# A change to a kernel

A Trainium2 kernel in Tile. Each change is traced through the code before it is run; then its result is given, and at the end why.

## The inputs

From the reference program:

~~~python
kernel_name = 'mk_xattn_seq_d1_seqx_r2_4a6faf'
~~~

The reference program's inputs, by name, type and shape:

~~~text
x: float32 [2, 2048, 512]
ctx_1024: float32 [2, 77, 512]
L0_xattn_enc_in_w: float32 [1536, 512]
L0_xattn_enc_in_b: float32 [1536]
L0_xattn_enc_out_w: float32 [512, 512]
L0_xattn_enc_out_b: float32 [512]
L0_xattn_enc_ff1_w: float32 [2048, 512]
L0_xattn_enc_ff1_b: float32 [2048]
L0_xattn_enc_ff2_w: float32 [512, 2048]
L0_xattn_enc_ff2_b: float32 [512]
L0_xattn_enc_n1_s: float32 [512]
L0_xattn_enc_n1_b: float32 [512]
L0_xattn_enc_n2_s: float32 [512]
L0_xattn_enc_n2_b: float32 [512]
L0_xattn_enc_rel: float32 [256, 16]
L0_xattn_dec_sa_in_w: float32 [1536, 512]
L0_xattn_dec_sa_in_b: float32 [1536]
L0_xattn_dec_sa_out_w: float32 [512, 512]
L0_xattn_dec_sa_out_b: float32 [512]
L0_xattn_dec_ca_in_w: float32 [1536, 512]
L0_xattn_dec_ca_in_b: float32 [1536]
L0_xattn_dec_ca_out_w: float32 [512, 512]
L0_xattn_dec_ca_out_b: float32 [512]
L0_xattn_dec_ff1_w: float32 [2048, 512]
L0_xattn_dec_ff1_b: float32 [2048]
L0_xattn_dec_ff2_w: float32 [512, 2048]
L0_xattn_dec_ff2_b: float32 [512]
L0_xattn_dec_n1_s: float32 [512]
L0_xattn_dec_n1_b: float32 [512]
L0_xattn_dec_n2_s: float32 [512]
L0_xattn_dec_n2_b: float32 [512]
L0_xattn_dec_n3_s: float32 [512]
L0_xattn_dec_n3_b: float32 [512]
L0_xattn_dec_rel_self: float32 [256, 16]
L0_xattn_dec_rel_cross: float32 [256, 16]
~~~

## The kernel

This version passes the check below. Parts that the changes do not touch are left out, as marked.

~~~python
import math
from contextlib import ExitStack
import concourse.bass as bass
import concourse.tile as tile
from concourse import mybir
from concourse.bass import ts
# ... lines 7 to 12 stand in the diff
PSUM = bass.MemoryType.PSUM
DRAM = bass.MemoryType.DRAM
P = 128
B, T, S, D = 2, 2048, 77, 512
H, HD, DFF = 16, 32, 2048
NC = D // P
NF = DFF // P
HC = P // HD
MB = 512
NMB = T // MB
TB = MB // P
EPS = 1e-6
SCALE = 1.0 / math.sqrt(HD)
NEG = -1e30
LOWEST = -3.0e38
_VECS = [
    ("enc_n1_s", D), ("enc_n1_b", D), ("enc_n2_s", D), ("enc_n2_b", D),
    ("dec_n1_s", D), ("dec_n1_b", D), ("dec_n2_s", D), ("dec_n2_b", D),
    ("dec_n3_s", D), ("dec_n3_b", D),
    ("enc_in_b", 3 * D), ("dec_sa_in_b", 3 * D), ("dec_ca_in_b", 3 * D),
    ("enc_ff1_b", DFF), ("dec_ff1_b", DFF),
]
_COL, NVEC = {}, 0
for _n, _w in _VECS:
    _COL[_n] = NVEC
    NVEC += _w // P
_ROWS = ["enc_bv", "enc_out_b", "enc_ff2_b", "sa_bv", "dec_sa_out_b", "ca_bv", "dec_ca_out_b", "dec_ff2_b"]
# ... lines 40 to 45 stand in the diff
    x, src = ins["x"], ins["ctx_1024"]
    out_rows = out.rearrange("b (m t p) d -> b m p t d", p=P, t=TB)
    x_rows = x.rearrange("b (m t p) d -> b m p t d", p=P, t=TB)
    def wchunk(name, c0, n=D):
        return ins[name][:, c0 : c0 + n].rearrange("(c p) o -> p c o", p=P)
    const = ctx.enter_context(tc.tile_pool(name="const", bufs=1))
    dram = ctx.enter_context(tc.tile_pool(name="dram", bufs=1, space=DRAM))
    ident = const.tile([P, P], F32, name="ident")
    make_identity(nc, ident)
    mhalf = const.tile([P, TB], F32, name="mhalf")
    qbias = const.tile([P, NC], F32, name="qbias")
    nc.gpsimd.memset(mhalf, -0.5)
    vecs = const.tile([P, NVEC], F32, name="vecs")
    ckT_d = dram.tile([P, NC, B * S], F32, name="ckT_d")
    cv_d = dram.tile([S, B, D], F32, name="cv_d")
    def vec(name, i):
        c = _COL[name] + i
        return vecs[:, c : c + 1]
    def row_into(t, name):
        i = _ROWS.index(name)
        nc.sync.dma_start(t, ins["rows"][i : i + 1, :].to_broadcast([P, D]))
    tz = [dram.tile([H, RB + 1, LT], F32, name=f"tz{m}", tag=f"tz{m}") for m in (0, 2)]
    tz.insert(1, None)
    tzg = [dram.tile([P + 1, LT], F32, name=f"tzg{g}", tag=f"tzg{g}") for g in range(NC)]
    def make_bias(m, rel, v):
        nc.vector.memset(v[:, m, :], 0.0)
        nc.vector.tensor_scalar(v[:, m, P : P + NREL], rel[:, m, :], rel[:, m, 0:1], None, ALU.subtract)
        nc.sync.dma_start(tz[m][:, :RB, :], v[:, m : m + 1, :].to_broadcast([H, RB, LT]))
    def self_load(rel):
        for r in range(HC):
            table = ins["rel"][1].rearrange("(g r) u -> r g u", r=HC)[r : r + 1, :, :P]
            nc.sync.dma_start(rel[r * RB : (r + 1) * RB], table.to_broadcast([RB, NC, P]))
    def self_bias(rel, v, g):
        nc.vector.tensor_scalar(v[:, g, P : 2 * P], rel[:, g, :], rel[:, g, 0:1], None, ALU.subtract)
        nc.sync.dma_start(tzg[g][:P, :], v[:, g, :])
    def bias_tile(dst, m, nq, nk, off, h0=0, step=1):
        flat = tz[m].rearrange("h b t -> h (b t)")[h0::step]
        for r0 in range(0, nq, RB):
            n = min(RB, nq - r0)
            o = off - r0
            skew = flat[:, o : o + RB * (LT - 1)].rearrange("h (b u) -> b h u", u=LT - 1)
# ... lines 87 to 104 left out
    y1 = [
        [dram.tile([P, TB, D], F32, name=f"y1_{b}_{m}", tag=f"y1_{b}_{m}") for m in range(NMB)]
# ... lines 107 to 109 left out
    with (
        tc.tile_pool(name="ac", bufs=1) as ac,
        tc.tile_pool(name="asb", bufs=1) as sb,
        tc.tile_pool(name="asm", bufs=3) as sm,
        tc.tile_pool(name="aps", bufs=1, space=PSUM) as ps,
        tc.manual_schedule(),
    ):
        kT = ac.tile([P, NC, T], F32, name="kT")
# ... lines 118 to 122 left out
        pts_all = ac.tile([P, 8, HC * P], F32, name="pts")
# ... lines 124 to 127 left out
        count = {"bank": 0, "banks": 7, "pts": 0, "oT": 0, "mm": 0}
        def bank():
            i = count["bank"] % count["banks"]
            count["bank"] += 1
            return psum[:, i, :]
        def in_turn(what, tile):
            i = count[what] % tile.shape[1]
            count[what] += 1
            return tile[:, i, :]
        def rows4(r):
            return slice(r * HD, (r + 1) * HD)
        nTs, qTs, ots, sums_of = {}, {}, {}, {}
        wbig, xs, xr = {}, {}, {}
        def small_w(c0, name="dec_sa_in_wT"):
            w = sb.tile([P, NC, P], F32, name="wqk", tag="wqk", bufs=2)
            nc.sync.dma_start(w, wchunk(name, c0, P))
            return w
        def big_w(kind, b, m):
            if wbig.get("is") != (kind, b, m):
# ... lines 147 to 152 left out
        def q_job(b, m, g):
            def run(w):
                mm = bank()
                for c in range(NC):
                    nc.tensor.matmul(mm, w[:, c, :], nTs[b, m][:, c, :], start=(c == 0), stop=(c == NC - 1))
                q = sb.tile([P, MB], F32, name="q", tag="q", bufs=3)
                nc.vector.tensor_scalar(q, mm, vec("dec_sa_in_b", g), SCALE, ALU.add, ALU.mult)
                qTs[b, m, g] = q
            return lambda: small_w(g * P), run, True
        def k_job(b, m, g):
            def run(w):
                mm = bank()
                for c in range(NC):
                    nc.tensor.matmul(mm, w[:, c, :], nTs[b, m][:, c, :], start=(c == 0), stop=(c == NC - 1))
                d, bi = kT[:, g, ts(m, MB)], vec("dec_sa_in_b", NC + g)
# ... lines 168 to 172 left out
        def v_job(b, m, t):
            def run(w):
                mm = bank()
# ... lines 176 to 181 left out
        def out_job(b, m, t):
            def run(w):
                x1 = xr.pop((b, m, t))
                mm = bank()
# ... lines 186 to 192 left out
        def residual_load(b, m, t, place=None):
            x1 = sb.tile([P, D], F32, name="xr", tag="xr", bufs=2) if place is None else place
# ... lines 195 to 202 left out
        def norm_load(b, m, t, place=None):
            x1 = sb.tile([P, D], F32, name="xt", tag="xt", bufs=2) if place is None else place
            nc.sync.dma_start(x1, x_rows[b, m, :, t, :])
            xs[b, m, t] = x1
        def norm_stats(b, m, t):
            x1 = xs[b, m, t]
            st = sm.tile([P, 6], F32, name="bnst", tag="bnst")
            mv = sm.tile([P, 2], F32, name="bnmv", tag="bnmv")
            nc.vector.bn_stats(st, x1)
            nc.vector.bn_aggr(mv, st)
            rs = sm.tile([P, 2], F32, name="rstd", tag="rstd")
# ... lines 214 to 216 left out
        def norm_center(b, m, t):
            x1, mv, rs = xs[b, m, t]
            xs[b, m, t] = x1
            engine = nc.gpsimd if (b, m) != (0, 0) else nc.vector
            engine.tensor_scalar(x1, x1, mv[:, 0:1], rs[:, 1:2], ALU.subtract, ALU.mult)
        def norm_turn(b, m, t, apart=False):
            xn = xs.pop((b, m, t))
# ... lines 224 to 226 left out
            pts = [bank()] * NC
            if apart:
                pts[0] = bank()
            for c in range(NC):
                nc.tensor.transpose(pts[c][:, ts(c, P)], xn[:, ts(c, P)], ident)
            for c in range(NC):
                d, pt = nT[:, c, ts(t, P)], pts[c]
# ... lines 234 to 238 left out
        def pieces(i):
# ... lines 240 to 244 left out
            out, k0 = [], 0
            for s in sizes:
                out.append((k0, s))
                k0 += s
            return out
        units = [(b, m, g, t) for b in range(B) for m in range(NMB) for g in range(NC) for t in range(TB)]
        stream = [(n, k0, kn) for n, u in enumerate(units) for k0, kn in pieces(u[1] * TB + u[3])]
        state = {}
        biases = {}
        def load_bias(b, m, g):
            bi = sb.tile([P, HC, 2 * P], F32, name="bias", tag="bias", bufs=2)
            flat = tzg[g].rearrange("a t -> (a t)")
            for r0 in range(0, P, RB):
                o = P - 1 - r0
                heads = flat[o : o + P * LT].rearrange("(h x) -> h x", x=RB * LT)
                skew = heads[:, : RB * (LT - 1)].rearrange("h (b u) -> b h u", u=LT - 1)
                nc.sync.dma_start(bi[r0 : r0 + RB], skew[:, :, : 2 * P])
            biases[b, m, g] = bi
        def probabilities(n):
            w = (units[n][1] + 1) * MB
            at = END - HC * w if n % 2 else 0
            return [pp[:, at + r * w : at + (r + 1) * w] for r in range(HC)]
        late_exps = []
        def exps(k):
            for _ in range(min(k, len(late_exps))):
                late_exps.pop(0)[1]()
        def scores(n, k0, kn):
            b, m, g, t = units[n]
            i = m * TB + t
# ... lines 274 to 280 stand in the diff
                if t == 0:
                    sums_of[b, m, g] = sm.tile([P, TB, HC], F32, name="sums", tag="sums")
            st = state[n]
            last = k0 + kn == i + 1
            q = qTs[b, m, g]
            banks = [bank() for _ in range(HC)]
            for r in range(HC):
                nc.tensor.matmul(
                    banks[r][:, : kn * P], q[rows4(r), ts(t, P)], kT[rows4(r), g, k0 * P : (k0 + kn) * P],
                    start=True, stop=True,
                )
            far = max(0, kn - 2) if last else kn
            col = st["col"]
            for r in range(HC):
                p, s, c = st["p"][r], banks[r], col
                if far:
                    nc.vector.tensor_scalar(
                        p[:, k0 * P : (k0 + far) * P], s[:, : far * P], 1.0, None, ALU.mult, ALU.max,
                        accum_out=st["mx"][:, r, c : c + 1],
                    )
                    c += 1
                if last:
                    w = (kn - far) * P
                    nc.vector.tensor_tensor_reduce(
                        p[:, (i + 1) * P - w : (i + 1) * P], s[:, far * P : kn * P],
                        biases[b, m, g][:, r, 2 * P - w :], 1.0, LOWEST, ALU.add, ALU.max,
                        accum_out=st["mx"][:, r, c : c + 1],
                    )
                    c += 1
            st["col"] = c
            if not last:
                return
            nc.vector.tensor_reduce(st["nm"], st["mx"][:, :, :c], AX.X, ALU.max, negate=True)
            for r in range(HC):
                p, nm, to = st["p"][r][:, : (i + 1) * P], st["nm"][:, r : r + 1], sums_of[b, m, g][:, t, r : r + 1]
                def run(p=p, nm=nm, to=to):
                    nc.scalar.activation(p, p, AF.Exp, bias=nm, accum_out=to)
                if m:
# ... lines 319 to 326 stand in the diff
                ks = range(k0, k0 + kn)
                if first:
                    loads += [[(n, k, r) for k in ks] for r in range(HC)]
                else:
                    loads += [[(n, k, r) for r in range(HC)] for k in ks]
            for o, load in enumerate(loads):
                pt = bank()
                pts = in_turn("pts", pts_all).rearrange("p (x q) -> p x q", q=P)
                for x, (n, k, r) in enumerate(load):
# ... lines 336 to 342 stand in the diff
                if o == min(3, len(loads) - 1):
                    exps(1)
            exps(1)
        def values(n, k0, kn):
            b, m, g, t = units[n]
            i = m * TB + t
            for k in range(k0, k0 + kn):
                ot = psum[:, 7, :].rearrange("p (t q) -> p t q", q=P)
                for r in range(HC):
                    nc.tensor.matmul(
                        ot[rows4(r), t, :], vv[:, k, ts(g * HC + r, HD)], got.pop((n, k, r)),
                        start=(k == 0), stop=(k == i),
                    )
# ... lines 356 to 369 stand in the diff
                nc.sync.dma_start(d[:, :, a, :].rearrange("r t q -> t r q"), rt[ts(a, RB), :])
            yield
            rb = sm.tile([P, TB, HC, HD], F32, name="rirows", tag="rirows", bufs=1).rearrange("p t r d -> p (t r d)")
            rows = d[:, :TB].rearrange("r t a q -> r (t a q)")
            for r in range(HC):
                nc.sync.dma_start(rb[rows4(r), :], rows[r : r + 1, :].to_broadcast([HD, MB]))
            yield
# ... lines 377 to 383 stand in the diff
            yield
            rb = bank()
            flat = rows.rearrange("p t r d -> p (t r d)")
            for t in range(TB):
                nc.tensor.transpose(rb[:, ts(t, P)], flat[:, ts(t, P)], ident)
            nc.vector.tensor_tensor(ots[b, m, g], rb, ots[b, m, g], ALU.mult)
            yield
        def encoder():
            NS = B * S
            at = [HC * MB * 2]
            def area(width, parts=P, n=None):
                o = at[0] if n is None else n
                if n is None:
                    at[0] += width
                return pp[:parts, o : o + width]
            def chunks(a):
                return a.rearrange("p (c n) -> p c n", c=NC)
            nTa = chunks(area(NC * NS))
            o0 = at[0]
            qTa, kTa, oTa = chunks(area(NC * NS)), chunks(area(NC * NS)), chunks(area(NC * NS))
            vva = area(B * D, S).rearrange("p (b d) -> p b d", b=B)
            eba = area(H * S, S).rearrange("p (h k) -> p h k", h=H)
            pra = [area(H * S, S), area(H * S, S, 2 * HC * MB - 2048)]
            row = area(D, S)
# ... lines 408 to 417 left out
            def load_row(name):
                i = _ROWS.index(name)
                nc.sync.dma_start(row, ins["rows"][i : i + 1, :].to_broadcast([S, D]))
# ... lines 421 to 424 left out
            def stats():
                for b in range(B):
                    st = sm.tile([P, 6], F32, name="bnst", tag="bnst")
                    mv = sm.tile([P, 2], F32, name="emv", tag="emv", bufs=2)
                    nc.vector.bn_stats(st[:S], e[:, b, :])
                    nc.vector.bn_aggr(mv[:S], st[:S])
                    rs = sm.tile([P, 2], F32, name="ers", tag="ers", bufs=2)
# ... lines 432 to 434 left out
            def center(b):
                mv, rs = keep.pop(("norm", b))
                xn = pra[0][:, ts(b, D)]
                nc.vector.tensor_scalar(xn, e[:, b, :], mv[:S, 0:1], rs[:S, 1:2], ALU.subtract, ALU.mult)
                return xn
            def turned(b, xn, n=None):
                pt = bank()
                for c in range(NC):
                    nc.tensor.transpose(pt[:, ts(c, P)][:, :S], xn[:, ts(c, P)], ident[:S, :S])
# ... lines 444 to 446 left out
                        nc.vector.tensor_copy(d, s)
                    else:
                        nc.vector.tensor_scalar(d, s, vec(f"enc_{n}_s", c), vec(f"enc_{n}_b", c), ALU.mult, ALU.add)
            def project(w, done, f0=0):
                for o in range(NC):
                    mm = bank()
                    for c in range(NC):
                        nc.tensor.matmul(
                            mm[:, :NS], w[:, c, ts(o, P)], nTa[:, c, :], start=(c == 0), stop=(c == NC - 1)
                        )
                    done(f0 + o, mm[:, :NS])
            def rows_of(xT, f0, b, w, add, dst):
                mm = bank()
                for c in range(NC):
                    nc.tensor.matmul(
                        mm[:S, :], xT[:, f0 + c, ts(b, S)], w[:, c, :], start=(c == 0), stop=(c == NC - 1)
                    )
                nc.vector.tensor_tensor(dst, mm[:S, :], add, ALU.add)
            def score(b):
                banks = [bank() for _ in range(HC)]
                for g in range(NC):
                    for r in range(HC):
                        nc.tensor.matmul(
                            banks[r][:S, ts(g, S)], qTa[rows4(r), g, ts(b, S)], kTa[rows4(r), g, ts(b, S)],
# ... lines 471 to 477 stand in the diff
                    nc.vector.tensor_tensor(pr[:, r], s, by_r[:, r], ALU.add)
                nc.vector.tensor_reduce(mx[:S], pr, AX.X, ALU.max)
                nc.gpsimd.tensor_tensor(
                    pr, pr, mx[:S, :, :, None].to_broadcast([S, HC, NC, S]), ALU.subtract
                )
            def exp(b):
# ... lines 484 to 490 stand in the diff
            def turn_p(b):
                pr = pra[b].rearrange("p (r g k) -> p r g k", r=HC, g=NC)
                for g in range(NC):
                    pt = bank()
                    for r in range(HC):
                        nc.tensor.transpose(pt[:S, ts(r, S)], pr[:, r, g, :], ident[:S, :S])
                    nc.vector.tensor_copy(ptsa[:, ts(g, HC * S)], pt[:S, : HC * S])
            def times_v(b):
                ot = bank()
                for g in range(NC):
                    for r in range(HC):
                        h = g * HC + r
                        nc.tensor.matmul(
                            ot[rows4(r), ts(g, S)], vva[:, b, ts(h, HD)], ptsa[:, h * S : (h + 1) * S],
                            start=True, stop=True,
                        )
                nc.vector.tensor_copy(oTa[:, :, ts(b, S)], ot[:, : NC * S].rearrange("p (g k) -> p g k", k=S))
            def relu(f, mm):
                nc.vector.tensor_scalar(hTa[:, f, :], mm, vec("enc_ff1_b", f), 0.0, ALU.add, ALU.max)
            def add_row():
                for b in range(B):
                    nc.gpsimd.tensor_tensor(e[:, b, :], e[:, b, :], row, ALU.add)
            nc.sync.dma_start(e, src.rearrange("b s d -> s b d"))
            def stage():
# ... lines 515 to 521 left out
            yield lambda: [turned(b, keep.pop(b), "n1") for b in range(B)]
# ... lines 523 to 570 left out
            yield lambda: [turned(b, keep.pop(b), "n2") for b in range(B)]
            def first(i):
# ... lines 573 to 577 left out
            for i in range(NC):
                yield lambda i=i: first(i)
            def second(i):
                for o in range(NC):
                    mm = bank()[:, :NS]
# ... lines 583 to 591 left out
            yield lambda: [turned(b, e[:, b, :]) for b in range(B)]
# ... lines 593 to 601 left out
        def norm_stages(y, n, row, place, done):
            keep = {}
            def stats():
                st = sm.tile([P, 6], F32, name="bnst", tag="bnst")
                mv = sm.tile([P, 2], F32, name="cmv", tag="cmv", bufs=4)
                rs = sm.tile([P, 3], F32, name="crs", tag="crs", bufs=4)
# ... lines 608 to 619 left out
            def turned():
                xn, pt, dst = keep["xn"], bank(), done()
                for c in range(NC):
                    nc.tensor.transpose(pt[:, ts(c, P)], xn[:, ts(c, P)], ident)
# ... lines 624 to 626 left out
            return stats, center, turned, add
        def q_group(o, w, nT, dst):
            mm = bank()
# ... lines 630 to 632 left out
        def attend_stages(q, kTc, v, y, biased, pr, pts, place, w_o, bi=None):
# ... lines 634 to 636 left out
            def score():
                mx = sm.tile([P, NC, HC], F32, name="cmx", tag="cmx", bufs=3)
                banks = [bank() for _ in range(HC)]
                for g in range(NC):
                    for r in range(HC):
                        nc.tensor.matmul(
                            banks[r][:, ts(g, S)], q(g)[rows4(r)], kTc[rows4(r), g, :], start=True, stop=True
                        )
                for r in range(HC):
                    s = banks[r][:, : NC * S].rearrange("p (g k) -> p g k", k=S)
# ... lines 647 to 650 left out
                    nc.vector.tensor_reduce(mx[:, :, r], s, AX.X, ALU.max)
                    nc.vector.tensor_tensor(d, s, mx[:, :, r, None].to_broadcast([P, NC, S]), ALU.subtract)
            def exp():
                nc.scalar.activation(pr, pr, AF.Exp)
            def sums():
                su = sm.tile([P, H], F32, name="csu", tag="csu", bufs=2)
                ri = sm.tile([P, H], F32, name="cri", tag="cri", bufs=2)
                nc.vector.tensor_reduce(su, prh, AX.X, ALU.add)
                nc.vector.reciprocal(ri, su)
                keep["ri"] = ri
            def normalize():
                ri = keep["ri"]
                nc.gpsimd.tensor_tensor(prh, prh, ri[:, :, None].to_broadcast([P, H, S]), ALU.mult)
            def turned():
                for g in range(NC):
                    pt = bank()
                    for r in range(HC):
                        nc.tensor.transpose(pt[:S, ts(r, P)], prh[:, g * HC + r, :], ident)
                    nc.scalar.copy(pts(g), pt[:S, :])
            def times_v():
                ot = bank()
                for g in range(NC):
                    for r in range(HC):
                        h = g * HC + r
                        nc.tensor.matmul(
                            ot[rows4(r), ts(g, P)], v[:, ts(h, HD)], pts(g)[:, ts(r, P)], start=True, stop=True
                        )
                keep["oT"], keep["bank"] = place(), ot
                nc.scalar.copy(keep["oT"], ot)
            def out():
                mm, oT = bank(), keep["oT"]
# ... lines 682 to 684 left out
            return score, exp, sums, normalize, turned, times_v, out, keep
        def first_cross():
# ... lines 687 to 692 left out
            prs = [pp[:, o + 4096 + i * H * S : o + 4096 + (i + 1) * H * S] for i in range(2)]
            o += 4096 + 2 * H * S
# ... lines 695 to 700 left out
            rows = {"dec_ca_out_b": kT[:, 0, 3 * MB :], "dec_ff2_b": kT[:, 3, 3 * MB :]}
            oT, xn = kT[:, 1, 3 * MB :], kT[:, 2, 3 * MB :]
            def pts(g):
                return kT[:S, g, 2 * MB : 3 * MB]
            def loads():
                for t in range(TB):
                    nc.sync.dma_start(ys[t], y1[0][0][:, t, :])
                for n, row in rows.items():
                    i = _ROWS.index(n)
                    nc.sync.dma_start(row, ins["rows"][i : i + 1, :].to_broadcast([P, D]))
# ... lines 711 to 717 left out
            at(0, loads)
            at(5, more_loads)
            for t in range(TB):
                y = lambda t=t: ys[t]
                fs = norm_stages(
                    y, "n2", rows["dec_ca_out_b"], lambda: xn, lambda t=t: nT[:, :, ts(t, P)]
# ... lines 724 to 728 left out
            for t in range(TB):
                y = lambda t=t: ys[t]
                fs = attend_stages(
                    lambda g, t=t: qT[:, g, ts(t, P)], kTc, vc, y, t < 2, prs[t % 2], pts, lambda: oT, wo
# ... lines 733 to 735 left out
                fs = norm_stages(y, "n3", rows["dec_ff2_b"], lambda: xn, lambda: slab)
# ... lines 737 to 743 left out
        blocks = [(b, m) for b in range(B) for m in range(NMB)]
        NU = NC * TB
        jobs = {n: [] for n in range(-1, len(units) + NU)}
        light = {n: [] for n in range(-1, len(units) + NU)}
        ahead = {n: [] for n in range(-1, len(units) + NU)}
        late = {n: [] for n in light}
        for x, (b, m) in enumerate(blocks):
            u = x * NU
            first = m == 0
            jobs[max(u - 5, -1)].append(q_job(b, m, 0))
            jobs[max(u - 4, -1)].append(k_job(b, m, 0))
            jobs[(u + 1 if first else u - 3 + (x == 1)) if x else -1].append(v_job(b, m, 0))
            jobs[(u + 2 if first else u - 2 + (x == 1)) if x else 1].append(v_job(b, m, 1))
            jobs[u + 3 if first else u + 1].append(v_job(b, m, 2))
            jobs[u + 4 if first else u + 2].append(v_job(b, m, 3))
# ... lines 759 to 763 left out
            for t in range(TB):
                end = x == len(blocks) - 1
                jobs[u + NU + (2 if end else 7) + t].append(out_job(b, m, t))
                if not end:
                    light[u + NU + 6 + t].append(lambda b=b, m=m, t=t: residual(b, m, t))
                elif t < 2:
                    light[u + NU - 1].append(lambda b=b, m=m, t=t: residual(b, m, t))
                if x:
                    light[u - NU + 5 + t].append(lambda b=b, m=m, t=t: norm_load(b, m, t))
                    ahead[u - NU + 6 + t].append(lambda b=b, m=m, t=t: norm_stats(b, m, t))
                    ahead[u - NU + 6 + t].append(lambda b=b, m=m, t=t: norm_center(b, m, t))
                    light[u - NU + 7 + t].append(lambda b=b, m=m, t=t: norm_turn(b, m, t))
            for g in range(NC):
                apart = not (x == len(blocks) - 1 and g >= NC - 2)
                d = spread(b, m, g) if apart else divide(b, m, g)
                for k in range(4 if apart else 2):
                    light[u + g * TB + TB + k].append(lambda d=d: next(d, None))
                at = u + g * TB - 3
                light[max(at, -1)].append(lambda b=b, m=m, g=g: load_bias(b, m, g))
        for t in range(TB):
            norm_load(0, 0, t, {2: pp[:, :D], 3: pp[:, 10624 : 10624 + D]}.get(t))
            if t == 0:
                nc.sync.dma_start(vecs, ins["vecs"])
        relg = kT[:, 1, MB : 2 * MB].rearrange("p (g u) -> p g u", u=P)
        vg = kT[:, 0, MB:].rearrange("p (g u) -> p g u", u=LT)
# ... lines 789 to 791 left out
        def load_next():
            while len(loaded) < min(len(queue), ran[0] + (5 if ran[0] < 4 else 3)):
# ... lines 794 to 799 left out
        v = pp[:H, 13056 : 13056 + 3 * LT].rearrange("h (m u) -> h m u", u=LT)
        nc.gpsimd.memset(vg[:, :, :P], 0.0)
        nc.gpsimd.memset(vg[:, :, 2 * P :], NEG)
        rel = pp[:H, 12288 : 12288 + 3 * NREL].rearrange("h (m u) -> h m u", u=NREL)
        nc.sync.dma_start(rel, ins["rel"].rearrange("m h u -> h m u"))
        def warm(k):
            idle = bank()
            for _ in range(k):
                nc.tensor.transpose(idle[:, :P], ident, ident)
        idle = bank()
        for _ in range(11):
            nc.tensor.matmul(idle[:, :P], ident, ident, start=True, stop=True)
        for t in range(TB + 2):
            if t < TB:
                norm_stats(0, 0, t)
            if 1 <= t <= TB:
                norm_center(0, 0, t - 1)
            if t == 2:
                self_bias(relg, vg, 0)
                load_next()
                row_into(bv, "sa_bv")
            if t >= 2:
                norm_turn(0, 0, t - 2, apart=True)
                warm(6)
        for n, stage in enumerate(encoder()):
            if n == 13:
                light[n + 1].append(stage)
            else:
                late[n + (n >= 10)].append(stage)
        light[-1].append(lambda: row_into(bo, "dec_sa_out_b"))
        light[0].append(lambda: [self_bias(relg, vg, g) for g in range(1, NC)])
        light[1].append(lambda: make_bias(0, rel, v))
        light[6].append(lambda: make_bias(2, rel, v))
        def slot(n):
            for f in light[n]:
                f()
            for _, run, _ in jobs[n]:
                load_next()
                run(loaded[ran[0]])
                ran[0] += 1
            for f in late[n]:
                f()
            if n == 5:
                load_next()
        for r, fs in first_cross().items():
            light[len(units) // 2 + 1 + r] += fs
        hT = kT.rearrange("p c (f n) -> p (c f) n", n=MB)
        vflat = vv.rearrange("p a d -> p (a d)")
        low, high = pp[:, : END // 2], pp[:, END // 2 :]
        nT2 = high[:, : NC * MB].rearrange("p (c n) -> p c n", n=MB)
        oflat = oT_all.rearrange("p a q -> p (a q)")
        prs = [oflat[:, : H * S], pts_all[:, 5:8, :].rearrange("p a k -> p (a k)")[:, : H * S]]
        kTc = pts_all[:, 4, : NC * S].rearrange("p (c k) -> p c k", k=S)
        n2_sums, o_sums, vc, qT = [high[:, (4 + k) * D : (5 + k) * D] for k in range(4)], [], [], []
        def big(i):
            return vflat[:, i * TB * D : (i + 1) * TB * D]
        ys = [big(i).rearrange("p (t d) -> p t d", t=TB) for i in (0, 1, 3)]
        def y_of(x, t):
            return ys[x % 3][:, t, :]
# ... lines 859 to 862 left out
        def early_loads():
            nc.sync.dma_start(nTt, nT3_d)
            row_into(bv, "dec_ca_out_b")
            for o in range(2):
                o_sums.append(sb.tile([P, NC, P], F32, name="wqk", tag="wqk", bufs=2).rearrange("p c o -> p (c o)"))
        def last_loads():
            t = sb.tile([P, MB], F32, name="q", tag="q", bufs=3)
            nc.sync.dma_start(t[:S, :], cv_d[:, 0, :])
            vc.append(t)
            xt_ring.append(sb.tile([P, MB], F32, name="q", tag="q", bufs=3))
        def late_loads():
# ... lines 874 to 877 left out
            for _ in range(2):
                t = sb.tile([P, HC, 2 * P], F32, name="bias", tag="bias", bufs=2)
                qT.append(t.rearrange("p (g a) k -> p g (a k)", g=2))
        xt_ring = []
        light[len(units) - 5].append(early_loads)
        light[len(units) - 1].append(last_loads)
        TOK = MB // 2
# ... lines 885 to 891 left out
        ones = {
            (0, 4): vflat[:, 12 * D :].rearrange("p (k z o) -> p k z o", k=4, z=4),
            (4, 7): kT[:, :, 3 * MB : 3 * MB + 3 * P].rearrange("p k (z o) -> p k z o", z=3),
# ... lines 895 to 897 left out
        def minus(engine, out, a, b):
            engine.tensor_tensor(out, a, b, ALU.subtract)
# ... lines 900 to 927 left out
        def w1_sums(n):
            raw = free[:, : 4 * D].rearrange("p (r k o) -> p r k o", r=2, k=NC)
            got = free[:, 4 * D :].rearrange("p (s k o) -> p s k o", s=4, k=2)
# ... lines 931 to 933 left out
            s1, s2, s3, s4 = (got[:, s] for s in range(4))
# ... lines 935 to 944 left out
        def wc_sums(name, turned):
            z = free.rearrange("p (z k o) -> p z k o", z=8, k=2)
            q = {}
            for i, (r, c) in enumerate(((0, 0), (0, 1), (1, 0), (1, 1))):
                nc.sync.dma_start(z[:, i], quarter(name, c, r) if turned else quarter(name, r, c))
                q[r, c] = z[:, i]
            s1, s2, s3, s4 = (z[:, 4 + i] for i in range(4))
            if turned:
# ... lines 953 to 965 left out
        for u, name, turned, dst in (
            (2 * NU, "dec_ca_in_wT", True, wq_d), (6 * NU, "dec_ca_out_wT", False, wo_d)
        ):
            light[u + 7].append(lambda name=name, turned=turned: wc_sums(name, turned))
            late[u + 8].append(lambda dst=dst: wc_store(dst))
        u = 2 * NU
        for c, k in enumerate((0, 2, 4, 10)):
            light[u + k + 2].append(lambda c=c: w2_store(c, 1))
            late[u + k + 1].append(lambda c=c: w2_store(c, 0))
        for c, k in enumerate((0, 2, 4, 10)):
            light[u + k].append(lambda c=c: w2_sums(c))
        u = 6 * NU
        for n, k in enumerate((0, 2, 4, 10)):
            light[u + k].append(lambda n=n: w1_sums(n))
            late[u + k + 1].append(lambda n=n: w1_store(n))
        ONE = (
# ... lines 982 to 989 left out
        TWO = (
# ... lines 991 to 999 left out
        per = len(first_slots) + 4 * len(TWO)
# ... lines 1001 to 1009 left out
        def cross_tiles(n):
            for j in Q_SLOTS.get(n, ()):
# ... lines 1012 to 1015 left out
            for j in O_SLOTS.get(n, ()):
# ... lines 1017 to 1032 left out
        tiles, fed, used = weight_tiles(), [0], [0]
        def feed(upto):
            while fed[0] < upto:
                src = next(tiles, None)
                if src is None:
                    return
                dst = w_ring[fed[0] % len(w_ring)]
                fed[0] += 1
                if len(src.shape) == 3:
                    dst = dst.rearrange("p (c o) -> p c o", c=2)
                nc.sync.dma_start(dst, src)
# ... lines 1044 to 1059 left out
        mixed = oflat[:, H * S : H * S + 12 * P].rearrange("p (k n) -> p k n", n=P)
# ... lines 1061 to 1107 left out
        def first_product(n):
# ... lines 1109 to 1111 left out
            name, by, chain, fresh, to = ONE[j]
            a, b = next_w(2), of_n(by)
            mm = psum[:, chains[0][chain][f0 % 2], :]
            for f in range(2):
                for c in range(2):
                    nc.tensor.matmul(
                        mm[:, ts(f, TOK)], a[:, c, ts(f, P)], b[:, c, :],
                        start=fresh and f == 0 and c == 0, stop=c == 1, skip_group_check=True,
                    )
            got = mm.rearrange("p (f n) -> p f n", f=2)
            f = (int(to[0]) - 1) * (NF // 2) + 2 * f0
            dst = hT[:, f : f + 2, ts(int(to[1]) - 1, TOK)]
            if to == "21":
                src = got
            elif to not in [p[4] for p in ONE[:j]]:
                nc.scalar.copy(dst, got)
                return
            else:
                ve.tensor_tensor(dst, dst, got, ALU.add)
# ... lines 1131 to 1133 left out
        after = {}
        def second_product(x, j, part):
            if j == 0 and part == 0:
                chains[0] = start_turn()
            name, by, chain, fresh, to = TWO[j]
            i1, i2 = chains[0][chain]
            for k in range(2 * part, min(2 * part + 2, 7)):
                bank_i, col = ((i1, 0), (i1, 1), (i1, 2), (i2, 1), (i2, 2), (i2, 0), (i2, 3))[k]
                lhs, w = lefts[j][k], next_w(4)
                for c in range(4):
                    nc.tensor.matmul(
                        psum[:, bank_i, ts(col, P)], lhs[:, c, :], w[:, c, :],
                        start=fresh and k in (0, 3) and c == 0, stop=c == 3, skip_group_check=True,
                    )
            one = psum[:, i1, :].rearrange("p (k n) -> p k n", n=P)
            two = psum[:, i2, :].rearrange("p (k n) -> p k n", n=P)
            c0 = 4 * (j % 2)
            if part == 1:
                nc.scalar.copy(mixed[:, 11], one[:, 0])
                ve.tensor_tensor(
                    mixed[:, c0 : 9 : 8 - c0], one[:, 1:3], mixed[:, 11:12].to_broadcast([P, 2, P]), ALU.add
# ... lines 1155 to 1157 left out
            ve.tensor_tensor(mixed[:, 9:11], two[:, 1:3], mixed[:, 8:9].to_broadcast([P, 2, P]), ALU.add)
# ... lines 1159 to 1173 left out
        def ff_slot(s):
            rows_later.pop(s, lambda: None)()
# ... lines 1176 to 1185 left out
            feed(used[0] + len(w_ring))
            after.pop(s, lambda: None)()
# ... lines 1188 to 1193 left out
        def cross(x):
            b, m = blocks[x]
            plan = [[] for _ in range(per)]
            def place(tag):
                if tag == "xr":
                    return lambda: sb.tile([P, D], F32, name=tag, tag=tag, bufs=2)
# ... lines 1200 to 1212 left out
            def q_product(j):
                if j == 0:
                    held["q"] = bank(), bank()
                name, by, chain, fresh, to = ONE[j]
                a, n, mm = next_w(2), of_n2(by), held["q"][chain]
                for f in range(2):
                    for c in range(2):
                        nc.tensor.matmul(
                            mm[:, ts(f, TOK)], a[:, c, ts(f, P)], n[:, c, :],
                            start=fresh and f == 0 and c == 0, stop=c == 1, skip_group_check=True,
                        )
                r, c = int(to[0]) - 1, int(to[1]) - 1
                got, dst = mm.rearrange("p (f n) -> p f n", f=2), qT[r][:, :, ts(c, TOK)]
                if to in [p[4] for p in ONE[:j]]:
                    nc.vector.scalar_tensor_tensor(dst, got, SCALE, dst, ALU.mult, ALU.add)
                else:
                    for f in range(2):
                        nc.scalar.activation(
                            dst[:, f, :], got[:, f, :], AF.Identity, bias=qbias[:, 2 * r + f : 2 * r + f + 1], scale=SCALE
# ... lines 1232 to 1240 left out
            def sums_o(t):
                s = {n: of_o(t, n) for n in ("S1", "S2", "S3", "S4", "11", "12", "21")}
                a21, a22 = (held["o", t + 1]["bank"][:, ts(c, TOK)] for c in range(2))
# ... lines 1244 to 1247 left out
            def o_product(t, j):
                if j == 0:
                    held["out"] = bank(), bank()
                name, by, chain, fresh, to = ONE[j]
                a, mm = of_o(t, name), held["out"][chain][:, :TOK]
                if by[0] == "T":
                    w = next_w(2)
                else:
                    r, c = int(by[0]) - 1, int(by[1]) - 1
                    w = wbt[:, 2 * r : 2 * r + 2, ts(c, TOK)]
                for c in range(2):
                    nc.tensor.matmul(
                        mm, a[:, ts(c, P)], w[:, c, :], start=fresh and c == 0, stop=c == 1, skip_group_check=True
# ... lines 1261 to 1278 left out
            for t in range(TB):
# ... lines 1280 to 1282 left out
                fs = attend_stages(
                    lambda g, t=t: qT[g // 2][:, g % 2, ts(t, P)], kTc, vc[0][:S, :], y, biased, prs[t % 2],
                    lambda g: pts_all[:S, g, :], place("xr"), wbt,
# ... lines 1286 to 1292 left out
                fs = norm_stages(y, "n3", bo, place("xt"), lambda t=t: nTt[:, :, ts(t, P)])
                at = (35, 36, 44, 45)[t]
                for k, f in zip((0, 2, 4), fs):
                    plan[at + k].append(f)
                rows_later[x * per + 15 + t] = fs[3]
            for fs in plan:
                for f in fs:
                    f()
                yield
        slot(-1)
        load_next()
        end = len(units)
        size = [m * TB + t + 1 for b, m, g, t in units]
        turned_to, scored_to, at = {n: 0 for n in range(end)}, {}, [0]
        def may_score():
            if at[0] == len(stream):
                return False
            n, k0, kn = stream[at[0]]
            same = n >= 2 and units[n][:2] == units[n - 2][:2]
            return n < 2 or turned_to[n - 2] >= (min(k0 + kn, size[n - 2]) if same else size[n - 2])
        def score_next():
            n, k0, kn = stream[at[0]]
            scores(n, k0, kn)
            scored_to[n] = k0 + kn
            at[0] += 1
# ... lines 1318 to 1350 stand in the diff
        late_loads()
        count.update(bank=0, banks=4)
        side = cross(1)
        slot(end)
        for s in range(4):
            ff_slot(s)
        for t in (2, 3):
            residual_add(*blocks[-1], t)
        slot(end + 1)
        for s in range(4, 8):
            next(side)
            ff_slot(s)
        for n in range(end + 2, end + 6):
            next(side)
            slot(n)
        nc.sync.dma_start(wbt, wchunk("dec_ca_out_wT", 0))
        row_into(bo, "dec_ff2_b")
        for t in range(TB):
            new_y(0, t)
        for x in range(len(blocks)):
            if x:
                side = cross(x + 1) if x + 1 < len(blocks) else iter(())
            for n in range(per):
                if x or n >= 8:
                    next(side, None)
                    ff_slot(x * per + n)
def _laid_out(inputs):
# ... lines 1378 to 1383 left out
    arrays["vecs"] = np.concatenate([g[n].reshape(-1, P).T for n, _ in _VECS], axis=1)
    values = {"enc_bv": g["enc_in_b"][2 * D :], "sa_bv": g["dec_sa_in_b"][2 * D :], "ca_bv": g["dec_ca_in_b"][2 * D :]}
    arrays["rows"] = np.stack([values[n] if n in values else g[n] for n in _ROWS])
# ... lines 1387 to 1405 left out
~~~

## The check

Each version is built for the chip and then run in the instruction-level simulator with its race detector on. The run must end, and the outputs must be finite and agree with the reference within bounds. A version can fail by a data race, a semaphore race, a deadlock, NaN or inf, wrong values, a read of memory that it has not written, or a refusal by the build. The simulator fills memory that was never written with NaN and refuses most reads of bytes that still belong to an earlier tile. Tile gives a tile its slot at its first write; tiles of one tag take their slots in the order in which the code first writes them, while other ready work may be reordered; a deadlock over slots is found when the kernel is built.

## Change 1, to the kernel above

~~~diff
--- before.py
+++ after.py
@@ -7,6 +7,7 @@
 from concourse.masks import make_identity
 from concourse._compat import with_exitstack
 F32 = mybir.dt.float32
+BF16 = mybir.dt.bfloat16
 AF = mybir.ActivationFunctionType
 ALU = mybir.AluOpType
 AX = mybir.AxisListType
@@ -40,6 +41,7 @@
 LT = 384
 RB = 32
 NREL = 2 * P - 1
+NPC = 5
 @with_exitstack
 def tile_encoder_decoder(ctx: ExitStack, tc: tile.TileContext, ins, out):
     nc = tc.nc
@@ -274,7 +276,7 @@
             if k0 == 0:
                 state[n] = {
                     "p": probabilities(n),
-                    "mx": sm.tile([P, HC, 8], F32, name="mx", tag="mx"),
+                    "mx": sm.tile([P, HC, NPC], F32, name="mx", tag="mx"),
                     "nm": sm.tile([P, HC], F32, name="nm", tag="nm"),
                     "col": 0,
                 }
@@ -319,8 +321,59 @@
                     late_exps.append((n, run))
                 else:
                     run()
+            if m:
+                split_max(n)
+        max_rows = {}
+        unspread = []
+        def split_max(n):
+            parts, nm = parts_of[n % 2], state[n]["nm"]
+            by = parts[:, : 3 * HC].rearrange("p (r x) -> p x r", x=3)
+            engine = nc.vector if units[n][1] == 2 else nc.gpsimd
+            left = sm.tile([P, HC], F32, name="left", tag="left", bufs=2)
+            engine.tensor_copy(by[:, 0], nm)
+            engine.tensor_tensor(left, nm, by[:, 0], ALU.subtract)
+            engine.tensor_copy(by[:, 1], left)
+            engine.tensor_tensor(by[:, 2], left, by[:, 1], ALU.subtract)
+            unspread.append(n)
+        def turn_max(upto):
+            while unspread and unspread[0] <= upto:
+                n = unspread.pop(0)
+                turned = sm.tile([P, RB], BF16, name="mt", tag="mt", bufs=2)
+                nc.vector.transpose(turned, parts_of[n % 2])
+                rows = max_rows[n] = rows_of_max[n % 2]
+                for a in range(P // RB):
+                    for x in range(3):
+                        o = a * RB + x
+                        nc.sync.dma_start(rows[x::HD, 0, ts(a, RB)], turned[o : o + 3 * HC : 3, :])
+        def far(n, k0, kn):
+            return units[n][1] > 0 and k0 + kn < units[n][1] * TB + units[n][3]
+        def far_turn(n, k0, kn):
+            b, m, g, t = units[n]
+            q, rows = qTs[b, m, g], max_rows[n]
+            banks = [bank() for _ in range(HC)]
+            for r in range(HC):
+                top = slice(r * HD, r * HD + 3)
+                nc.tensor.matmul(
+                    banks[r][:, : kn * P], one[top, :].to_broadcast([3, P]), rows[top].to_broadcast([3, kn, P]),
+                    start=True, stop=False, skip_group_check=True,
+                )
+            for k in range(kn):
+                for r in range(HC):
+                    nc.tensor.matmul(
+                        banks[r][:, ts(k, P)], kT[rows4(r), g, ts(k0 + k, P)], q[rows4(r), ts(t, P)],
+                        start=False, stop=k == kn - 1, skip_group_check=True,
+                    )
+            for r in range(HC):
+                pts = in_turn("pts", pts_all)
+                nc.scalar.activation(pts[:, : kn * P], banks[r][:, : kn * P], AF.Exp)
+                for k in range(kn):
+                    got[n, k0 + k, r] = pts[:, ts(k, P)]
+            exps(1)
         got = {}
         def turn(pieces):
+            if far(*pieces[0]):
+                far_turn(*pieces[0])
+                return
             first = units[pieces[0][0]][1] == 0
             loads = []
             for n, k0, kn in pieces:
@@ -336,7 +389,7 @@
                     nc.tensor.transpose(pt[:, ts(x, P)], state[n]["p"][r][:, ts(k, P)], ident)
                     got[n, k, r] = pts[:, x, :]
                 w = len(load) * P
-                if o % 2 if first else o >= (len(loads) + 1) // 2:
+                if o % 2 or units[n][1] == NMB - 1:
                     nc.vector.tensor_copy(pts[:, : len(load), :], pt[:, :w])
                 else:
                     nc.scalar.copy(pts[:, : len(load), :], pt[:, :w])
@@ -356,14 +409,19 @@
                 if t == TB - 1 and k == i:
                     o = ots[b, m, g] = in_turn("oT", oT_all)
                     (nc.vector.tensor_copy if m else nc.scalar.copy)(o, psum[:, 7, :])
-        ri_of = [const.tile([P, RB], F32, name=f"ri{i}") for i in range(2)]
+        ri_of = [const.tile([P, RB], F32, name=f"ri{i}") for i in range(1)]
         for t in ri_of:
             nc.vector.memset(t, 1.0)
+        parts_of = [const.tile([P, RB], BF16, name=f"parts{i}") for i in range(2)]
+        rows_of_max = [const.tile([P, 1, P], BF16, name=f"max_rows{i}") for i in range(2)]
+        one = const.tile([P, 1], BF16, name="one")
+        for t in (*parts_of, one):
+            nc.gpsimd.memset(t, 1.0)
         rec_d = [dram.tile([HC, 2 * TB, HC, RB], F32, name=f"rec{i}", tag=f"rec{i}") for i in range(2)]
         def spread(b, m, g):
-            ri, d = ri_of[g % 2], rec_d[g % 2]
+            ri, d = ri_of[0], rec_d[g % 2]
             nc.vector.reciprocal(ri[:, : TB * HC], sums_of[b, m, g].rearrange("p t r -> p (t r)"))
-            rt = sm.tile([P, RB], F32, name="rt", tag="rt", bufs=2)
+            rt = sm.tile([P, RB], F32, name="rt", tag="rt", bufs=1)
             nc.vector.transpose(rt, ri)
             yield
             for a in range(P // RB):
@@ -377,7 +435,7 @@
             nc.gpsimd.tensor_tensor(ots[b, m, g], rb, ots[b, m, g], ALU.mult)
             yield
         def divide(b, m, g):
-            ri = sm.tile([P, TB, HC], F32, name="ri", tag="ri", bufs=2)
+            ri = sm.tile([P, TB, HC], F32, name="ri", tag="ri", bufs=1)
             nc.vector.reciprocal(ri, sums_of[b, m, g])
             rows = sm.tile([P, TB, HC, HD], F32, name="rirows", tag="rirows", bufs=1)
             nc.vector.tensor_copy(rows, ri[:, :, :, None].to_broadcast([P, TB, HC, HD]))
@@ -471,7 +529,7 @@
                             start=True, stop=True,
                         )
                 pr = pra[b].rearrange("p (r g k) -> p r g k", r=HC, g=NC)
-                mx = sm.tile([P, HC, NC], F32, name="emx", tag="emx", bufs=2)
+                mx = sm.tile([P, HC, NC], F32, name="cmx", tag="cmx", bufs=3)
                 by_r = eba.rearrange("p (g r) k -> p r g k", r=HC)
                 for r in range(HC):
                     s = banks[r][:S, : NC * S].rearrange("p (g k) -> p g k", k=S)
@@ -484,7 +542,7 @@
                 nc.scalar.activation(pra[b], pra[b], AF.Exp)
             def normalize(b):
                 pr = pra[b].rearrange("p (h k) -> p h k", k=S)
-                su = sm.tile([P, H], F32, name="esu", tag="esu", bufs=2)
+                su = sm.tile([P, H], F32, name="csu", tag="csu", bufs=2)
                 nc.vector.tensor_reduce(su[:S], pr, AX.X, ALU.add)
                 nc.vector.reciprocal(su[:S], su[:S])
                 nc.gpsimd.tensor_tensor(pr, pr, su[:S, :, None].to_broadcast([S, H, S]), ALU.mult)
@@ -1318,33 +1376,36 @@
         score_next()
         score_next()
         slot(0)
-        i = 0
-        while i < len(stream):
-            n = stream[i][0]
-            pair = [p for p in stream[i : i + 2] if p[0] == n]
+        before = None
+        for n, k0, kn in stream:
+            m = units[n][1]
             while scored_to.get(n) != size[n]:
                 score_next()
-            while any(u == n for u, _ in late_exps):
-                exps(1)
-            ends = pair[-1][1] + pair[-1][2] == size[n]
+            ends = k0 + kn == size[n]
             if ends:
+                while any(u == n for u, _ in late_exps):
+                    exps(1)
                 for f in ahead[n + 1]:
                     f()
-            turn(pair)
+            turn_max(n)
+            turn([(n, k0, kn)])
             if n == end - 2:
-                for _, k0, _ in pair:
-                    feed(k0 + 4)
-            turned_to[n] = pair[-1][1] + pair[-1][2]
+                feed(k0 + 4)
+            turn_max(n + 1)
+            turned_to[n] = k0 + kn
+            if before:
+                values(*before)
             if ends and n + 1 < end:
                 slot(n + 1)
             if may_score():
                 score_next()
-            exps(2 if units[n][1] == 1 else 1)
-            for p in pair:
-                values(*p)
-            while may_score() and (len(pair) > 1 or units[n][1] == 0):
+            exps({1: 2, 2: 1}.get(m, 0))
+            if not m:
+                values(n, k0, kn)
+            before = (n, k0, kn) if m else None
+            while may_score():
                 score_next()
-            i += len(pair)
+        values(*before)
         xt_ring += [sb.tile([P, D], F32, name="xt", tag="xt", bufs=2) for _ in range(2)]
         for t in (2, 3):
             residual_load(*blocks[-1], t, pts_all[:, 2 * t - 3, :])
~~~

### Trace

1. The diff, hunk by hunk.
- `BF16` and `NPC = 5` are added; `mx` shrinks from [P, HC, 8] to [P, HC, 5].
- `split_max(n)` is called at the end of `scores` for m > 0. It writes `parts_of[n % 2]` (bf16) and tag `left`.
- `turn_max` writes tag `mt` by DVE transpose, then 12 DMAs into `rows_of_max[n % 2]`.
- `far_turn` uses four PSUM banks, `one`, `kT`, `q` and `pts_all`.
- The copy engine choice in `turn` changes.
- `ri_of` has one tile; `rt` and `ri` get bufs=1; `emx` and `esu` move to tags `cmx` and `csu`.
- The main loop turns one piece per trip, and `values` is delayed by one piece for m > 0.

2. Does `mx` hold its columns? Each far piece takes one column and the last piece up to two. With kn ≤ 4 (a bank holds 512 columns) and i+1 = 16, sizes 4,4,4,4 give columns 0,1,2 and then 3,4, so five. The sizes are computed in lines 240 to 244, which are left out. The reduce reads only `[:, :, :c]`.

3. `split_max`. `by` views columns 0..11 of `parts` as column r*3+x. Term x=0 is bf16(nm), `left` = nm − term 0, x=1 is bf16(left), and x=2 is the remainder. The three sum to nm to about 24 bits. All operands are SBUF and start at partition 0, so GpSimd is legal. Columns 12..31 come from `nc.gpsimd.memset(t, 1.0)`, so the transpose reads written bytes. The call sits after `if not last: return`, so `nm` exists.

4. `turn_max` indices. The Trainium skill, page "VectorE: DVE Perf Modes", says the DVE transposes 32×32 blocks only. So `turned[a*32 + j, q]` = `parts[a*32 + q, j]`. The source `turned[o : o + 12 : 3]` with o = a*32+x is partitions a*32+x+3r for r = 0..3, which is column 3r+x. The destination `rows[x::HD, 0, ts(a, RB)]` is partitions x, x+32, x+64, x+96. Hence `rows[r*32+x, a*32+q]` holds term x of head r for query a*32+q. Both sides are bf16 and [4, 32], so there is no cast on the sync queue, and the partition step stays in dim 0. `top` reads partitions r*32..r*32+2, all 128 columns, which are exactly the bytes written. The unwritten rest of `max_rows` is not read.

5. Are the double buffers overwritten early? n=16 is the first unit with m=1. Its `split_max` is issued before `turn_max(16)`, because the loop `while scored_to.get(n) != size[n]` comes first. `parts_of[0]` is rewritten by `split_max(18)`, which needs `turned_to[16]`, set after `turn_max(16)`. `rows_of_max[n % 2]` is rewritten by n+2, popped only by `turn_max(n + 1)` during unit n+1 or later, after every turn of n is issued. Both close.

6. The `far_turn` values. Which pieces are far? For n with m=1, t=3 (i=7), a piece (0,4) has 4 < 7 and is far. For t=0 (i=4), a piece ending at 4 is not far. A far piece ends at key block i−2 or earlier, and the bias covers only blocks i−1 and i, so no bias is needed.
The seed matmul computes `one[3,P].T @ rows[3, kn*P]`, which is nm[r, q] in every partition, with `start=True`. The Trainium skill, page "PSUM — Partial Sum Buffer", states that such a matmul clears the bits of the bank and sets them on the columns it writes. The following `start=False` matmuls therefore add kT.T @ q, [keys, queries], onto the seed. The same page states that matmuls complete in program order. `nm` is the negated maximum and `q` carries SCALE, so Exp gives the transposed probabilities that the transpose path gives. Each row tile r has its own bank, and lhsT and rhs both start at partition r*32. `pts[:, : kn * P]` fits the slot's 512 columns. The broadcasts are step-0 free dims; whether the builder accepts a step-0 stationary operand, the Trainium skill does not say.

7. Late exps. The drain `while any(u == n ...)` now runs only when `ends`. Is there a piece that is neither far nor last, which would transpose `p` before its Exp? That needs k0+kn = i, so a last piece of size 1. With i=4, sizes (4,1) would do it, (3,2) would not. In `scores` a last piece of size 1 would add bias only on block i and skip block i−1, whose bias `bi` holds (2P wide). For i > 0 the printed `far = max(0, kn - 2)` is built for last pieces of at least 2. The sizes themselves are left out. The sums written by `accum_out` are drained before `slot(n + 1)` of the last piece.

8. `pts_all` ring of 8 slots with delayed `values`. A far piece takes 4 slots, and a near piece kn ≤ 4. Trip j writes 4 slots, then `values(before)` reads the 4 of trip j−1. Trip j+1 overwrites those after their reads are issued. At most 8 are live, which fits exactly. For m=0 a piece takes HC = 4 slots. At n=64 (b=1, m=0), `turn` writes 4 slots while the last piece of unit 63 is pending in 4 others, and `values(*before)` then runs. No overlap.

9. Does the delay of `values` starve its readers? Formerly `values` of unit n's last piece ran after `slot(n + 1)`. Now it runs in the first trip of unit n+1, before `slot(n + 2)`. For unit (g, t=3) = u+4g+3, `spread` step k runs in slot u+4g+4+k. `ots` is first used at k=3 in `spread` and at k=1 in `divide` (slot n+2), both after `values`. The final unit 127 is covered by `values(*before)` after the loop, and slot(end+1) follows it. At the batch change, v jobs of block (1,0) sit in slot u+1 = 65, issued in the single trip of unit 64 after `if before: values(*before)`. So the old `vv` is read first. v(t=0) then lands before `values(64)`, as before. Bank 7 region t=0 is restarted only after the copy of group g, since the order of `values` calls is kept.

10. Tile lifetimes. `far_turn` reads `q` during unit n's turns, later than `scores` did. Tag `q` has bufs=3. The q job of the next block is at u−5, and those for g > 0 are in left-out lines. At slot u−5 (unit g=2, t=3 ending) the live tiles are g=2, whose far turns are already issued, g=3 and the new one, so three. `kT` is newly read in turns. `k_job(b=1, m=0, g=0)` at slot 60 overwrites g=0 columns while units 60..63 read g=3. `first_cross` uses `kT[:, g, 2*MB:]` from slot 65, after unit 63's turns. The k jobs for g > 0 are left out; a job for g=3 near slot 72 is far from unit 63.

11. Single buffers. `ri_of[0]` is written and transposed in the same step k=0, both on DVE with Tile's dependency. `rt` is read by DMAs at k=1, before the next group's k=0 four slots later. `ri` in `divide` is read at once. `cmx` [P,4,4] and `csu` [P,16] match the shapes of the shared tags, and each is consumed within its stage. The SBUF total cannot be formed; the new tiles are small and the tags `emx` and `esu` vanish.

12. Feed. `feed(k0 + 4)` at n=126 sees the same k0 values, one per trip.

13. Weighing. No traced line gives a certain fault. The riskiest new access is the seed matmul's read of `rows[top]`, closed by the 12 DMAs into `rows[x::HD, 0, ts(a, RB)]`, issued through `turn_max(n)` before `turn`. The open risks are a refusal of the broadcast matmul operands, the partition-strided DMA or lack of space, and the piece sizes that are left out. The forecast is a pass.

Verdict before the run: it passes the check (chance of passing: 66 in 100).

### Result

The version passed the check. It also gave the right result on a Trainium2 chip.

## Why change 1 passed

A near version failed with a data race:

~~~text
PsumBankConflict: PSUM bank conflict (core 0): PE WRITE(psum_109) and the earlier PE WRITE(psum_109) both use PSUM bank 2, partitions 0-31, and nothing orders them: the earlier instruction is PE instruction #695 and engine PE is only synchronized with PE instructions through #688. PSUM collision: two Tensor Engine matmuls from different row tiles (stationary operands at SBUF partitions 32 and 0, tiling mode 32x128) write the same PSUM bank quadrant (partitions 0-127 and 0-127) without ordering. The PE array runs different row tiles of one tiling mode concurrently; on trn2 this is NRT error 1004 (PSUM_COLLISION) at 4 or more fp32 columns per matmul and silently wrong sums at 1-2 columns.
[cut]
~~~

From that version to this one (the hunks that bear on the fault; one other is left out):

~~~diff
--- before.py
+++ after.py
@@ -339,6 +339,11 @@
             while unspread and unspread[0] <= upto:
                 n = unspread.pop(0)
-                max_rows[n] = sm.tile([P, 1, RB], BF16, name="mt", tag="mt", bufs=3)
-                nc.vector.transpose(max_rows[n][:, 0], parts_of[n % 2])
+                turned = sm.tile([P, RB], BF16, name="mt", tag="mt", bufs=2)
+                nc.vector.transpose(turned, parts_of[n % 2])
+                rows = max_rows[n] = rows_of_max[n % 2]
+                for a in range(P // RB):
+                    for x in range(3):
+                        o = a * RB + x
+                        nc.sync.dma_start(rows[x::HD, 0, ts(a, RB)], turned[o : o + 3 * HC : 3, :])
         def far(n, k0, kn):
             return units[n][1] > 0 and k0 + kn < units[n][1] * TB + units[n][3]
@@ -347,13 +352,10 @@
             q, rows = qTs[b, m, g], max_rows[n]
             banks = [bank() for _ in range(HC)]
-            by_k = [bk[:, : kn * P].rearrange("p (k a q) -> p k a q", k=kn, a=HC) for bk in banks]
-            for turned in range(HC):
-                for a in range(HC):
-                    r = (a + turned) % HC
-                    nc.tensor.matmul(
-                        by_k[r][:, :, a, :], chosen[rows4(a), r : r + 1].to_broadcast([RB, P]),
-                        rows[rows4(a)].to_broadcast([RB, kn, RB]),
-                        start=turned == 0, stop=False, skip_group_check=True,
-                    )
+            for r in range(HC):
+                top = slice(r * HD, r * HD + 3)
+                nc.tensor.matmul(
+                    banks[r][:, : kn * P], one[top, :].to_broadcast([3, P]), rows[top].to_broadcast([3, kn, P]),
+                    start=True, stop=False, skip_group_check=True,
+                )
             for k in range(kn):
                 for r in range(HC):
@@ -412,11 +414,8 @@
             nc.vector.memset(t, 1.0)
         parts_of = [const.tile([P, RB], BF16, name=f"parts{i}") for i in range(2)]
-        chosen = const.tile([P, HC], BF16, name="chosen")
-        for t in parts_of:
+        rows_of_max = [const.tile([P, 1, P], BF16, name=f"max_rows{i}") for i in range(2)]
+        one = const.tile([P, 1], BF16, name="one")
+        for t in (*parts_of, one):
             nc.gpsimd.memset(t, 1.0)
-        def choose():
-            by = ident.rearrange("p (a j) -> p j a", a=HC)
-            for r in range(HC):
-                nc.vector.tensor_reduce(chosen[:, r : r + 1], by[:, 3 * r : 3 * r + 3, :], AX.XY, ALU.max)
         rec_d = [dram.tile([HC, 2 * TB, HC, RB], F32, name=f"rec{i}", tag=f"rec{i}") for i in range(2)]
         def spread(b, m, g):
~~~

The riskiest place is the seeding of the four PSUM banks in `far_turn`. The deciding rule stands in the message and on the PSUM page named in step 6: matmuls from different row tiles of one tiling mode run concurrently and must not write one bank quadrant unordered.

In the near version the seed took its stationary operand from `chosen[rows4(a), r : r + 1]` and wrote `by_k[r]`, with `r = (a + turned) % HC`. Bank r thus received row tile a = r at `turned` 0 and a = (r − 1) % 4 at `turned` 1. The bank of r = 1 got partition 32 first and partition 0 later, which matches the message: "stationary operands at SBUF partitions 32 and 0". In issue order this is the first time two row tiles share a bank among the seed matmuls; the printed lines do not fix the bank number 2 or the instruction number #695.

The passing version seeds with `one[top, :]` and `rows[top]`, where `top = slice(r * HD, r * HD + 3)`. Every matmul into `banks[r]`, including the later `kT[rows4(r), ...]` matmuls, has its stationary operand start at SBUF partition r*32, so each bank sees one row tile. The 12 DMAs into `rows[x::HD, 0, ts(a, RB)]` make this possible: they gather the three terms of head r for all 128 queries onto partitions r*32 to r*32+2.

The trace in hindsight. Step 6 decided it: "Each row tile r has its own bank", with step 4's index map (4 × 3 = 12 DMAs).

Step 10 is false in "At slot u−5 (unit g=2, t=3 ending)". `slot(n + 1)` runs in the last trip of unit n, so slot u−5 is issued at the end of unit u−6 (g=2, t=2), and the far turns of unit g=2, t=3 are still to come. The count of three `q` tiles against bufs=3 does not depend on this. Step 9 puts the v jobs of block (1,0) in slot 65; only t=0 sits there, the others in slots 66 to 68, which are later still. Step 12 stands: the old loop `for _, k0, _ in pair` fed the same k0 values.

Steps 2 and 7 rested on the left-out sizes in `pieces`; step 10 on left-out q and k jobs; step 11 formed no SBUF total. The build and run settle those doubts, the step-0 broadcast operands and the partition-strided DMA; the chip run also gave the right result.

To carry over. When a change adds matmuls with 32-row operands that accumulate into a shared PSUM bank, list for each bank the start partition of every stationary operand that writes it. Unless a wait or an explicit drain orders them, all those of one tiling mode that write the same bank quadrant must start at the same partition.
